# A change to a kernel

A Trainium2 kernel in raw Bass. Each change is traced through the code before it is run; then its result is given, and at the end why.

## The kernel

This version passes the check below. Parts that the changes do not touch are left out, as marked.

~~~python
from contextlib import ExitStack
import concourse.bass as bass
from concourse import mybir
F32 = mybir.dt.float32
BF16 = mybir.dt.bfloat16
U8 = mybir.dt.uint8
ALU = mybir.AluOpType
ACT = mybir.ActivationFunctionType
P = 128
H, D = 16, 16
TOPK = 32
MAXPOS = 128
EPS = 1e-5
NEG = -3.0e38
CHUNKS = 24
HQ = 4
PD = 32
BAND = 5
QROWS = 96
PAIRS = [(0, 0), (0, 1), (1, 0), (1, 1), (0, 2), (2, 0)]
def holder(tick):
    def hold(eng, sem, value):
        eng.wait_ge(sem, value)
        if not isinstance(value, int):
            eng.sem_inc(tick, 1)
    return hold
def attention_ffn_kernel(nc, x, Wq, bq, Wk, bk, Wv, bv, Wo, bo, gates, rel, k0, k1, k2, s0, s1, s2, out):
    B, T, C = x.shape
    F0, F1 = k0.shape[1], k1.shape[1]
    KB = T // P
    NCH = B * 2
    CH = T // 2
    CT = CH // P
    CK = C // P
    QUADS = H // HQ
    TILES = KB * HQ
    BW = BAND * P
    FV = T // 2 + 2 * P
    assert CK == 2 and H * D == C and F0 == 1024 and F1 == 1024
    fvec = nc.dram_tensor("fvec", [H, FV], F32).ap()
    toep = nc.dram_tensor("toep", [H, P, 3 * BW], BF16).ap()
    q_parts = nc.dram_tensor("q_parts", [B, 3, C, T], BF16).ap()
    k_parts = nc.dram_tensor("k_parts", [B, 3, C, T], BF16).ap()
# ... lines 44 to 50 stand in the diff
            return (lambda n, s, d=F32: ctx.enter_context(nc.sbuf_tensor(n, s, d)),
                    lambda n, s, d=F32: ctx.enter_context(nc.psum_tensor(n, s, d)),
                    lambda n: ctx.enter_context(nc.semaphore(n)))
        sb, _, _ = tensors(whole)
# ... lines 55 to 70 stand in the diff
                project(nc, tensors(ctx), locals())
        with ExitStack() as ctx:
            attend(nc, tensors(ctx), locals())
def setup(nc, makers, g):
    sb, psum, sem = makers
    x, Wq, bq, Wk, bk, Wv, bv, Wo, bo = (g[n] for n in ("x", "Wq", "bq", "Wk", "bk", "Wv", "bv", "Wo", "bo"))
    gates, rel, k0, k1, k2, s0, s1, s2 = (g[n] for n in ("gates", "rel", "k0", "k1", "k2", "s0", "s1", "s2"))
    ident, flip, woT, wT, w0, w1, w2 = (g[n] for n in ("ident", "flip", "woT", "wT", "w0", "w1", "w2"))
    bqk, bvB, boB, scales = (g[n] for n in ("bqk", "bvB", "boB", "scales"))
    fvec, toep, far_q, block_of_key = (g[n] for n in ("fvec", "toep", "far_q", "block_of_key"))
    C, T, KB, CK, QUADS, BW, FV = (g[n] for n in ("C", "T", "KB", "CK", "QUADS", "BW", "FV"))
    NR = 2 * MAXPOS - 1
    w_nat = sb("w_nat", [P, 4, CK, C])
    kb0 = sb("kb0", [P, 2 * CK, 1024], U8)
    kb1 = sb("kb1", [P, 8, 1024], U8)
    kb2 = sb("kb2", [P, 8, C], U8)
    gateB = sb("gateB", [P, H])
    wo_pad = sb("wo_pad", [P, CK, H, PD])
# ... lines 89 to 98 left out
    t_f = sb("t_f", [P, 4, BW])
    t_part = sb("t_part", [P, 4, 3, BW], BF16)
    ps_w = psum("ps_w", [P, 3, CK, C])
    ps_o = psum("ps_o", [P, QUADS, C])
# ... lines 103 to 106 left out
    band_in = sem("band_in")
# ... lines 108 to 112 left out
    pool_step = sem("pool_step")
# ... lines 114 to 117 left out
    with nc.Block() as block:
        @block.sync
        def _(sp):
            with nc.allow_non_contiguous_dma("short vectors"):
# ... lines 122 to 126 left out
                for dst, src in ((kb0, k0), (kb1, k1), (kb2, k2)):
                    sp.dma_start(dst[:, :, :], src.rearrange("(k p) n -> p k n", p=P)).then_inc(loaded, 16)
                for n, b in enumerate((bq, bk)):
                    sp.dma_start(bqk[:, n, :], b.rearrange("(m p) -> p m", p=P)).then_inc(loaded, 16)
                sp.dma_start(bvB[:, :], bv.partition_broadcast(P)).then_inc(loaded, 16)
                sp.dma_start(boB[:, :], bo.partition_broadcast(P)).then_inc(loaded, 16)
                sp.dma_start(gateB[:, :], gates.partition_broadcast(P)).then_inc(loaded, 16)
                for n, s in enumerate((s0, s1, s2)):
                    sp.dma_start(scales[:, n:n + 1], s.partition_broadcast(P)).then_inc(loaded, 16)
# ... lines 136 to 138 left out
            for n in range(H // 4):
                if n:
                    sp.wait_ge(band_done, n)
                for h in range(4 * n, 4 * n + 4):
                    src = bass.AP(tensor=fvec.tensor, offset=h * FV, ap=[[1, P], [1, BW]])
                    sp.dma_start(t_f[:, h % 4, :], src).then_inc(band_in, 16)
# ... lines 145 to 148 left out
            sp.dma_start(block_of_key, onehot[:, :, :].rearrange("r b c -> r (b c)")).then_inc(far_out, 16)
            for s in range(3):
                sp.wait_ge(far_done, s + 1)
                sp.dma_start(far_q[s], f_wide[:, :, :, :].rearrange("r h i c -> r h (i c)")).then_inc(far_out, 16)
# ... lines 153 to 155 left out
        def _(pool):
            def link(ins, count=[0]):
                count[0] += 1
                ins.then_inc(pool_step, 1)
                pool.wait_ge(pool_step, count[0])
# ... lines 161 to 176 left out
        def _(dve):
# ... lines 178 to 181 left out
            def parts(dst, src):
# ... lines 183 to 186 left out
                return dve.tensor_copy(dst(2), src)
# ... lines 188 to 196 left out
            for o in range(CK):
                dve.tensor_tensor(wo_pad[:, o, :, 0:D], w_nat[:, 3, o, :].rearrange("p (h d) -> p h d", d=D),
                                  gateB[:, :].unsqueeze(2).broadcast_to([P, H, D]), ALU.mult)\
                   .then_inc(wo_ready, 1)
            dve.tensor_tensor(w0[:, :, :], kb0[:, 0:CK, :], kb0[:, CK:2 * CK, :], ALU.subtract)
            for dst, src in ((w1, kb1), (w2, kb2)):
                dve.tensor_scalar(dst[:, :, :], src[:, :, :], 2.0, -1.0, ALU.mult, ALU.add)
            dve.tensor_scalar(scales[:, 0:1], scales[:, 0:1], 4.0, None, ALU.mult)
            dve.tensor_scalar(scales[:, 1:2], scales[:, 1:2], 2.0, None, ALU.mult)
            dve.tensor_scalar(bqk[:, 0, :], bqk[:, 0, :], D ** -0.5, None, ALU.mult)
            for n in range(H // 4):
                dve.wait_ge(band_in, 64 * (n + 1))
# ... lines 209 to 214 left out
            link(dve.tensor_tensor(f_a[:, :, :], lo, m_lo[:, :].unsqueeze(1).broadcast_to([KB, H, KB]), ALU.mult))
            link(dve.tensor_tensor(f_b[:, :, :], hi, m_hi[:, :].unsqueeze(1).broadcast_to([KB, H, KB]), ALU.mult))
            link(dve.tensor_tensor(f_a[:, :, :], f_a[:, :, :], f_b[:, :, :], ALU.add))
# ... lines 218 to 225 left out
        def _(pe):
            pe.wait_ge(loaded, LOADS)
            pe.wait_ge(ident_done, 1)
            for w in range(3):
                for kk in range(CK):
                    for o in range(CK):
                        last = pe.transpose(ps_w[:, w, kk, o * P:(o + 1) * P],
                                            w_nat[:, w, o, kk * P:(kk + 1) * P], ident[:, :])
            last.then_inc(turned, 1)
            pe.wait_ge(wo_ready, CK)
            for q in range(QUADS):
                for o in range(CK):
                    last = pe.transpose(ps_o[:, q, o * P:(o + 1) * P],
                                        wo_pad[:, o, q * HQ:(q + 1) * HQ, :].rearrange("p h d -> p (h d)"),
                                        ident[:, :])
            last.then_inc(turned, 1)
        @block.scalar
        def _(act):
            act.wait_ge(turned, 1)
            for w in range(3):
                act.activation(wT[:, w, :, :], ps_w[:, w, :, :], ACT.Copy)
            act.wait_ge(turned, 2)
            for q in range(QUADS):
# ... lines 249 to 262 stand in the diff
    stats = sb("stats", [P, CT, 6])
    mv = sb("mv", [P, CT, 2])
    var = sb("var", [P, CT])
    std = sb("std", [P, CT])
    rstd = sb("rstd", [P, CT])
    newt = sb("newt", [P, CT])
# ... lines 269 to 278 stand in the diff
    x_in = sem("x_in")
    x_used = sem("x_used")
    var_ready = sem("var_ready")
    std_ready = sem("std_ready")
    xn_ready = sem("xn_ready")
    dve_step = sem("dve_step2")
    pool_step = sem("pool_step2")
    xbo_ready = sem("xbo_ready")
    x_turned = sem("x_turned")
    xnT_ready = sem("xnT_ready")
    wide_ready = sem("wide_ready")
    wide_taken = sem("wide_taken")
    slim_ready = sem("slim_ready")
    slim_taken = sem("slim_taken")
    parts_ready = sem("parts_ready")
    parts_out = [sem("parts_out0"), sem("parts_out1")]
    v_out = sem("v_out")
    res_out = sem("res_out")
    hold = holder(sem("tick"))
    DVE_STEPS = CT + CT + 5 + 1
    def chunks(eng, body):
        body(0, True, False)
        with eng.Fori(1, NCH - 1) as c:
            body(c, False, False)
        body(NCH - 1, False, True)
    with nc.Block() as block:
        @block.sync
        def _(sp):
            def load_x(c):
# ... lines 308 to 331 stand in the diff
        def _(pool):
            pool.memset(vt[:, :, :, :], 0.0).then_inc(xbo_ready, 1)
            def add_bias(c):
                hold(pool, x_in, 16 * (c + 1))
                pool.tensor_tensor(xbo[:, :, :], xt[:, :, :],
                                   boB[:, :].unsqueeze(1).broadcast_to([P, CT, C]), ALU.add)\
                    .then_inc(xbo_ready, 1)
# ... lines 339 to 361 stand in the diff
        @block.vector
        def _(dve):
            def norm(c):
                base = c * DVE_STEPS
                hold(dve, x_in, 16 * (c + 1))
                for t in range(CT):
                    dve.bn_stats(stats[:, t, :], xt[:, t, :]).then_inc(dve_step, 1)
                hold(dve, dve_step, base + CT)
                for t in range(CT):
                    dve.bn_aggr(mv[:, t, :], stats[:, t, :]).then_inc(dve_step, 1)
                hold(dve, dve_step, base + 2 * CT)
                dve.tensor_scalar(var[:, :], mv[:, :, 1], EPS, None, ALU.add).then_inc(var_ready, 1)
                hold(dve, std_ready, c + 1)
                dve.reciprocal(rstd[:, :], std[:, :]).then_inc(dve_step, 1)
                hold(dve, dve_step, base + 2 * CT + 1)
                dve.tensor_tensor(newt[:, :], rstd[:, :], rstd[:, :], ALU.mult).then_inc(dve_step, 1)
                hold(dve, dve_step, base + 2 * CT + 2)
                dve.tensor_tensor(newt[:, :], newt[:, :], var[:, :], ALU.mult).then_inc(dve_step, 1)
                hold(dve, dve_step, base + 2 * CT + 3)
                dve.tensor_scalar(newt[:, :], newt[:, :], -0.5, 1.5, ALU.mult, ALU.add).then_inc(dve_step, 1)
                hold(dve, dve_step, base + 2 * CT + 4)
                dve.tensor_tensor(rstd[:, :], rstd[:, :], newt[:, :], ALU.mult).then_inc(dve_step, 1)
                hold(dve, dve_step, base + 2 * CT + 5)
                for t in range(CT):
                    last = dve.tensor_scalar(xn[:, t, :], xt[:, t, :], mv[:, t, 0:1], rstd[:, t:t + 1],
                                             ALU.subtract, ALU.mult)
                    if t == CT - 1:
                        last.then_inc(xn_ready, 1)
                hold(dve, xn_ready, c + 1)
                dve.sem_inc(x_used, 1)
                dve.sem_inc(dve_step, 1)
            def body(c, first, last):
# ... lines 394 to 400 stand in the diff
                       .then_inc(slim_taken, 1)
# ... lines 402 to 415 stand in the diff
        @block.scalar
        def _(act):
            def root(c):
                act.wait_ge(var_ready, c + 1)
# ... lines 420 to 443 stand in the diff
        def _(pe):
            def body(c, first, last):
                pe.wait_ge(xn_ready, c + 1)
                if not first:
                    pe.wait_ge(xnT_ready, CK * c)
                for kk in range(CK):
                    for t in range(CT):
                        tr = pe.transpose(ps_x[:, kk, t * P:(t + 1) * P], xn[:, t, kk * P:(kk + 1) * P],
                                          ident[:, :])
                tr.then_inc(x_turned, 1)
# ... lines 454 to 466 stand in the diff
                for u in range(QK):
                    w, m = u // CK, u % CK
# ... lines 469 to 497 stand in the diff
    cand = sb("cand", [P, 4, 8 * (CHUNKS + 1)])
    rest = sb("rest", [P, 8 + 3 * CHUNKS])
    eighth = sb("eighth", [P, CHUNKS])
    unseen = sb("unseen", [P, 2])
    hides = sb("hides", [P, 2])
    hidden_sb = sb("hidden_sb", [1, 4])
    ones = sb("ones", [P, 1])
    e_sb = sb("e_sb", [P, 4, T])
# ... lines 506 to 513 left out
    attnT = sb("attnT", [P, 2, P])
    y = sb("y", [P, 2, C])
    acc = sb("acc", [P, 2, KB, C])
# ... lines 517 to 524 stand in the diff
    out_sent = sem("out_sent")
    s_ready = sem("s_ready")
    s_taken = sem("s_taken")
# ... lines 528 to 531 left out
    hidden_ready = sem("hidden_ready")
    hidden_in = sem("hidden_in")
# ... lines 534 to 537 left out
    p_ready = sem("p_ready")
# ... lines 539 to 541 left out
    rwide_ready = sem("rwide_ready")
    pv_ready = sem("pv_ready")
    pv_taken = sem("pv_taken")
# ... lines 545 to 553 stand in the diff
        with eng.Fori(1, NQ) as q:
            for i in range(TILES):
                body(q, i, False)
        if lag:
            for i in range(lag):
                body(NQ, i, False)
# ... lines 560 to 614 stand in the diff
                qi, j, slot = i // HQ, i % HQ, q % 2
                t = q * TILES + i
                ps = ps_s[:, i % 2, :]
                near = range(max(qi - 3, 0), min(qi + 2, KB))
                for half in range(2):
                    blocks = [k for k in near if k // 4 == half]
                    mm = pe.matmul(ps[:, half * 512:(half + 1) * 512],
                                   q_sb[0:K_ROWS, slot, j, qi * P:(qi + 1) * P],
                                   k_sb[0:K_ROWS, slot, j, half * 512:(half + 1) * 512],
                                   start=True, stop=not blocks)
                    for s in range(3 if blocks else 0):
# ... lines 626 to 633 stand in the diff
                        pe.wait_ge(pT_ready, 2 * t - 1 + half)
                    for k in range(4 * half, 4 * half + 4):
                        tr = pe.transpose(ps_t[:, half, (k % 4) * P:(k % 4 + 1) * P],
                                          e_sb[:, i % 4, k * P:(k + 1) * P], ident[:, :])
                    tr.then_inc(p_turned, 1)
            def body(q, i, first):
                t = q * TILES + i
                over = isinstance(q, int) and q == NQ
                if not over:
# ... lines 643 to 656 stand in the diff
                    pe.wait_ge(hides_ready, t - 2)
                    if not (first and i < 4):
# ... lines 659 to 665 stand in the diff
                    turn(t - 5, i - 5)
                if i % HQ == PE_PV % HQ and not (first and i < PE_PV) and not (over and i >= PE_PV):
                    m = q * KB + (i - PE_PV) // HQ
                    mp = ((i - PE_PV) // HQ) % 2
# ... lines 670 to 677 stand in the diff
                                           start=(k == 0), stop=(k == KB - 1))
                    pe.wait_ge(rwide_ready, m + 1)
                    mm = pe.transpose(ps_o[:, P:2 * P], rwide[:, :, :].rearrange("p j d -> p (j d)"), ident[:, :])
                    mm.then_inc(pv_ready, 1)
# ... lines 682 to 692 stand in the diff
        def _(act):
            def body(q, i, first):
                t = q * TILES + i
                over = isinstance(q, int) and q == NQ
                if not over:
                    act.wait_ge(s_ready, t + 1)
                    if not (first and i < 4):
                        act.wait_ge(p_ready, t - 3)
                    act.activation(s_sb[:, i % 4, :], ps_s[:, i % 2, :], ACT.Copy).then_inc(s_taken, 1)
                if not (first and i < 2) and not (over and i >= 2):
                    act.wait_ge(neg_ready, t - 1)
                    if not (first and i < 6):
# ... lines 705 to 710 stand in the diff
                        act.wait_ge(pv_ready, q * KB + (i - 12) // HQ + 1)
                    for half in range(2):
# ... lines 713 to 722 stand in the diff
                    if not (first and i == PV_LAG + 1):
# ... lines 724 to 735 stand in the diff
        def _(pool):
            pool.memset(ones[:, :], 1.0).then_inc(ones_ready, 1)
            def body(q, i, first):
                t = q * TILES + i
                over = isinstance(q, int) and q == NQ
                if not over:
                    hold(pool, max_ready, t + 1)
                    if not (first and i < 4):
# ... lines 744 to 749 stand in the diff
                        hold(pool, rden_ready, m + 1)
                        if not (first and i < 2 * HQ):
                            hold(pool, pv_ready, m)
# ... lines 753 to 755 left out
                if i % HQ == (PV_LAG + 1) % HQ and not (first and i < PV_LAG + 1) and not (over and i > PV_LAG):
                    m = q * KB + (i - PV_LAG - 1) // HQ
                    mp = ((i - PV_LAG - 1) // HQ) % 2
                    hold(pool, pv_taken, m + 1)
                    if not (first and i < PV_LAG + 1 + 2 * HQ):
                        hold(pool, y_ready, m - 1)
                    pool.tensor_tensor(attnT[:, mp, :], oT[:, :], rT[:, :], ALU.mult).then_inc(attn_ready, 1)
# ... lines 763 to 774 stand in the diff
            CHAIN = 2 * (TOPK // 8) - 1
            def part_of(s, c):
                n = (T // 4 - c + CHUNKS - 1) // CHUNKS
# ... lines 778 to 780 left out
            def exact(i):
# ... lines 782 to 789 left out
                dve.sem_inc(exact_step, 1 - CHAIN)
            def body(q, i, first):
                t = q * TILES + i
                over = isinstance(q, int) and q == NQ
                chunks = iter([] if over else range(CHUNKS))
                picks = not (first and i < 1) and not (over and i >= 1)
# ... lines 796 to 805 left out
                if not over:
                    hold(dve, s_taken, t + 1)
                if picks:
                    tp = top[:, (i - 1) % 4, :]
                    src = cand[:, (i - 1) % 4, 0:8 + 3 * CHUNKS]
                    deep = cand[:, (i - 1) % 4, 0:8]
                    dve.wait_ge(cand_ready, 1)
                    dve.sem_inc(cand_ready, -1)
# ... lines 814 to 816 left out
                    dve.max(tp[:, 0:8], src).then_inc(top_step, 1)
                    if over:
                        dve.wait_ge(top_step, 2)
                        dve.sem_inc(max_ready, 1)
                    else:
                        fill(3)
                    for n in range(1, TOPK // 8):
                        dve.wait_ge(top_step, 2 * n)
                        dve.match_replace(rest[:, :], tp[:, 8 * n - 8:8 * n], src if n == 1 else rest[:, :], NEG)\
# ... lines 826 to 833 left out
                if masks:
                    hold(dve, hidden_in, t - 1)
# ... lines 836 to 840 left out
                    mp, j = ((i - 2) // HQ) % 2, (i - 2) % HQ
                    dve.scalar_tensor_tensor(out=e, in0=s, scalar=top[:, (i - 2) % 4, TOPK - 1:TOPK], in1=e,
                                             op0=ALU.is_ge, op1=ALU.mult, accum_out=den[:, mp, j:j + 1])\
                       .then_inc(p_ready, 1)
                if picks:
                    dve.wait_ge(top_step, CHAIN + 2)
                    dve.sem_inc(top_step, -(CHAIN + 2))
                    dve.tensor_tensor(hides[:, (i - 1) % 2:(i - 1) % 2 + 1], unseen[:, (i - 1) % 2:(i - 1) % 2 + 1],
                                      tp[:, TOPK - 1:TOPK], ALU.is_gt).then_inc(hides_ready, 1)
                if masks and j == HQ - 1:
# ... lines 851 to 854 left out
                    dve.reciprocal(rden[:, mp, :], den[:, mp, :]).then_inc(rden_ready, 1)
# ... lines 856 to 875 left out
~~~

## The check

Each version is built for the chip and then run in the instruction-level simulator with its race detector on. The run must end, and the outputs must be finite and agree with the reference within bounds. A version can fail by a data race, a semaphore race, a deadlock, NaN or inf, wrong values, a read of memory that it has not written, or a refusal by the build. The simulator fills memory that was never written with NaN and refuses most reads of bytes that still belong to an earlier tile.

## Change 1, to the kernel above

~~~diff
--- before.py
+++ after.py
@@ -44,7 +44,7 @@
     v_pad = nc.dram_tensor("v_pad", [B, P, H, KB, PD], F32).ap()
     far_q = nc.dram_tensor("far_q", [3, KB, H, T], BF16).ap()
     block_of_key = nc.dram_tensor("block_of_key", [KB, T], BF16).ap()
-    resid = nc.dram_tensor("resid", [B, T, C], F32).ap()
+    x_parts = nc.dram_tensor("x_parts", [B, P, CK, 3, T], BF16).ap()
     nc.disable_value_cache = True
     with ExitStack() as whole:
         def tensors(ctx):
@@ -55,16 +55,16 @@
         ident = sb("ident", [P, P])
         flip = sb("flip", [P, P], BF16)
         woT = sb("woT", [P, QUADS, C])
+        w0 = sb("w0", [P, CK, F0], BF16)
+        w1 = sb("w1", [P, F0 // P, F1], BF16)
+        w2 = sb("w2", [P, F1 // P, C], BF16)
+        scales = sb("scales", [P, 3])
         with ExitStack() as early:
             sbe, _, _ = tensors(early)
             wT = sbe("wT", [P, 3, CK, C])
-            w0 = sbe("w0", [P, CK, F0])
-            w1 = sbe("w1", [P, F0 // P, F1])
-            w2 = sbe("w2", [P, F1 // P, C])
             bqk = sbe("bqk", [P, 2, CK])
             bvB = sbe("bvB", [P, C])
             boB = sbe("boB", [P, C])
-            scales = sbe("scales", [P, 3])
             with ExitStack() as ctx:
                 setup(nc, tensors(ctx), locals())
             with ExitStack() as ctx:
@@ -249,14 +249,11 @@
                 act.activation(woT[:, q, :], ps_o[:, q, :], ACT.Copy)
 def project(nc, makers, g):
     sb, psum, sem = makers
-    x, ident, wT, w0, w1, w2 = (g[n] for n in ("x", "ident", "wT", "w0", "w1", "w2"))
-    bqk, bvB, boB, scales = (g[n] for n in ("bqk", "bvB", "boB", "scales"))
-    q_parts, k_parts, v_pad, resid = (g[n] for n in ("q_parts", "k_parts", "v_pad", "resid"))
-    C, CK, CT, CH, NCH, F0, F1 = (g[n] for n in ("C", "CK", "CT", "CH", "NCH", "F0", "F1"))
-    FK = F0 // P
+    x, out, ident, wT, bqk, bvB, boB = (g[n] for n in ("x", "out", "ident", "wT", "bqk", "bvB", "boB"))
+    x_parts, q_parts, k_parts, v_pad = (g[n] for n in ("x_parts", "q_parts", "k_parts", "v_pad"))
+    C, CK, CT, CH, NCH = (g[n] for n in ("C", "CK", "CT", "CH", "NCH"))
     QK = 2 * CK
-    WIDE = QK + 2 * FK
-    SLIM = 2 * CT
+    NP = CK + QK
     xt = sb("xt", [P, CT, C])
     xbo = sb("xbo", [P, CT, C])
     xn = sb("xn", [P, CT, C])
@@ -269,10 +266,8 @@
     xnT = sb("xnT", [P, CK, CH])
     piece = sb("piece", [P, 2, CH])
     part = sb("part", [P, 2, 3, CH], BF16)
+    left = sb("left", [P, 2, CH])
     vt = sb("vt", [P, H, CT, PD])
-    h0 = sb("h0", [P, FK, CH])
-    h1 = sb("h1", [P, FK, CH])
-    res = sb("res", [P, CT, C])
     ps_x = psum("ps_x", [P, CK, CH])
     ps_wide = psum("ps_wide", [P, 2, CH])
     ps_slim = psum("ps_slim", [P, 2, 512])
@@ -308,24 +303,27 @@
                 sp.dma_start(xt[:, :, :], x[c // 2].rearrange("(h t p) e -> h p t e", p=P, h=2)[c % 2])\
                   .then_inc(x_in, 16)
             def body(c, first, last):
+                sp.wait_ge(xbo_ready, c + 2)
+                sp.dma_start(out[c // 2].rearrange("(h t p) e -> h p t e", p=P, h=2)[c % 2], xbo[:, :, :])\
+                  .then_inc(res_out, 16)
                 if not last:
                     sp.wait_ge(x_used, 2 * (c + 1))
                     load_x(c + 1)
-                for n in range(QK):
-                    sp.wait_ge(parts_ready, c * QK + n + 1)
-                    dst = (q_parts if n < CK else k_parts)[c // 2].rearrange(
-                        "s (m p) (h t) -> h m p s t", p=P, h=2)[c % 2, n % CK]
+                for n in range(NP):
+                    sp.wait_ge(parts_ready, c * NP + n + 1)
+                    if n < CK:
+                        dst = x_parts[c // 2].rearrange("p k s (h t) -> h k p s t", h=2)[c % 2, n]
+                    else:
+                        dst = (q_parts if n < 2 * CK else k_parts)[c // 2].rearrange(
+                            "s (m p) (h t) -> h m p s t", p=P, h=2)[c % 2, n % CK]
                     sp.dma_start(dst, part[:, n % 2, :, :]).then_inc(parts_out[n % 2], 16)
-                sp.wait_ge(slim_taken, c * SLIM + CT)
+                sp.wait_ge(slim_taken, (c + 1) * CT)
                 sp.dma_start(v_pad[c // 2].rearrange("p h (f k) d -> f p h (k d)", f=2)[c % 2],
                              vt[:, :, :, :].rearrange("p h k d -> p h (k d)")).then_inc(v_out, 16)
-                sp.wait_ge(slim_taken, (c + 1) * SLIM)
-                sp.dma_start(resid[c // 2].rearrange("(h t p) e -> h p t e", p=P, h=2)[c % 2], res[:, :, :])\
-                  .then_inc(res_out, 16)
             load_x(0)
             chunks(sp, body)
             for n in range(2):
-                sp.wait_ge(parts_out[n], 16 * NCH * QK // 2)
+                sp.wait_ge(parts_out[n], 16 * NCH * NP // 2)
             sp.wait_ge(v_out, 16 * NCH)
             sp.wait_ge(res_out, 16 * NCH)
         @block.gpsimd
@@ -339,23 +337,28 @@
                 hold(pool, xbo_ready, c + 2)
                 pool.sem_inc(x_used, 1)
             def body(c, first, last):
-                for n in range(QK):
-                    hold(pool, wide_taken, c * WIDE + n + 1)
+                for n in range(NP):
+                    if n < CK:
+                        hold(pool, xnT_ready, CK * c + n + 1)
+                        src = xnT[:, n, :]
+                    else:
+                        hold(pool, wide_taken, c * QK + n - CK + 1)
+                        src = piece[:, n % 2, :]
                     if not (first and n < 2):
-                        hold(pool, parts_out[n % 2], 16 * (c * (QK // 2) + n // 2))
-                    src, dst = piece[:, n % 2, :], part[:, n % 2, :, :]
-                    steps = (c * QK + n) * 4
-                    pool.tensor_copy(dst[:, 0, :], src).then_inc(pool_step, 1)
-                    hold(pool, pool_step, steps + 1)
-                    pool.tensor_tensor(src, src, dst[:, 0, :], ALU.subtract).then_inc(pool_step, 1)
-                    hold(pool, pool_step, steps + 2)
-                    pool.tensor_copy(dst[:, 1, :], src).then_inc(pool_step, 1)
-                    hold(pool, pool_step, steps + 3)
-                    pool.tensor_tensor(src, src, dst[:, 1, :], ALU.subtract).then_inc(pool_step, 1)
-                    hold(pool, pool_step, steps + 4)
-                    pool.tensor_copy(dst[:, 2, :], src).then_inc(parts_ready, 1)
+                        hold(pool, parts_out[n % 2], 16 * (c * (NP // 2) + n // 2))
+                    dst = part[:, n % 2, :, :]
+                    for s in range(3):
+                        pool.tensor_copy(dst[:, s, :], src).then_inc(parts_ready if s == 2 else pool_step, 1)
+                        if s < 2:
+                            pool.wait_ge(pool_step, 2 * s + 1)
+                            pool.tensor_tensor(left[:, s, :], src, dst[:, s, :], ALU.subtract)\
+                                .then_inc(pool_step, 1)
+                            src = left[:, s, :]
+                            pool.wait_ge(pool_step, 2 * s + 2)
+                            if s == 1:
+                                pool.sem_inc(pool_step, -4)
                 if not last:
-                    hold(pool, slim_taken, (c + 1) * SLIM)
+                    hold(pool, res_out, 16 * (c + 1))
                     add_bias(c + 1)
             add_bias(0)
             chunks(pool, body)
@@ -394,7 +397,7 @@
                 if not first:
                     hold(dve, v_out, 16 * c)
                 for t in range(CT):
-                    hold(dve, slim_ready, c * SLIM + t + 1)
+                    hold(dve, slim_ready, c * CT + t + 1)
                     dve.tensor_tensor(vt[:, :, t, 0:D],
                                       ps_slim[:, t % 2, 0:C].rearrange("p (h d) -> p h d", d=D),
                                       bvB[:, :].rearrange("p (h d) -> p h d", d=D), ALU.add)\
@@ -402,14 +405,6 @@
                 if not last:
                     hold(dve, x_turned, c + 1)
                     norm(c + 1)
-                hold(dve, xbo_ready, c + 2)
-                if not first:
-                    hold(dve, res_out, 16 * c)
-                for t in range(CT):
-                    hold(dve, slim_ready, c * SLIM + CT + t + 1)
-                    dve.scalar_tensor_tensor(out=res[:, t, :], in0=ps_slim[:, t % 2, 0:C],
-                                             scalar=scales[:, 2:3], in1=xbo[:, t, :],
-                                             op0=ALU.mult, op1=ALU.add).then_inc(slim_taken, 1)
             norm(0)
             hold(dve, xbo_ready, 1)
             chunks(dve, body)
@@ -420,24 +415,20 @@
                 act.activation(std[:, :], var[:, :], ACT.Sqrt).then_inc(std_ready, 1)
             def body(c, first, last):
                 act.wait_ge(x_turned, c + 1)
+                if not first:
+                    act.wait_ge(parts_ready, (c - 1) * NP + CK)
                 for kk in range(CK):
                     act.activation(xnT[:, kk, :], ps_x[:, kk, :], ACT.Copy).then_inc(xnT_ready, 1)
-                for u in range(WIDE):
-                    act.wait_ge(wide_ready, c * WIDE + u + 1)
-                    src = ps_wide[:, u % 2, :]
-                    if u < QK:
-                        if not (first and u < 2):
-                            act.wait_ge(parts_ready, c * QK + u - 1)
-                        w, m = u // CK, u % CK
-                        act.activation(piece[:, u % 2, :], src, ACT.Identity, bias=bqk[:, w, m:m + 1],
-                                       scale=D ** -0.5 if w == 0 else 1.0).then_inc(wide_taken, 1)
-                    else:
-                        layer, m = (u - QK) // FK, (u - QK) % FK
-                        dst = (h0, h1)[layer]
-                        act.activation(dst[:, m, :], src, ACT.Relu, scale=scales[:, layer:layer + 1])\
-                           .then_inc(wide_taken, 1)
-                    if u == QK and not last:
-                        root(c + 1)
+                for u in range(QK):
+                    act.wait_ge(wide_ready, c * QK + u + 1)
+                    if not (first and u < 2):
+                        act.wait_ge(parts_ready, c * NP + CK + u - 1 if u >= 2 else c * NP - 1 + u)
+                    w, m = u // CK, u % CK
+                    act.activation(piece[:, u % 2, :], ps_wide[:, u % 2, :], ACT.Identity,
+                                   bias=bqk[:, w, m:m + 1], scale=D ** -0.5 if w == 0 else 1.0)\
+                       .then_inc(wide_taken, 1)
+                if not last:
+                    root(c + 1)
             root(0)
             chunks(act, body)
         @block.tensor
@@ -454,13 +445,13 @@
                 pe.wait_ge(xnT_ready, CK * (c + 1))
                 def wide(u, k, lhs, rhs):
                     if not (first and u < 2):
-                        pe.wait_ge(wide_taken, c * WIDE + u - 1)
+                        pe.wait_ge(wide_taken, c * QK + u - 1)
                     for n in range(k):
                         mm = pe.matmul(ps_wide[:, u % 2, :], lhs(n), rhs(n), start=(n == 0), stop=(n == k - 1))
                     mm.then_inc(wide_ready, 1)
                 def slim(u, k, lhs, rhs):
                     if not (first and u < 2):
-                        pe.wait_ge(slim_taken, c * SLIM + u - 1)
+                        pe.wait_ge(slim_taken, c * CT + u - 1)
                     for n in range(k):
                         mm = pe.matmul(ps_slim[:, u % 2, 0:C], lhs(n), rhs(n), start=(n == 0), stop=(n == k - 1))
                     mm.then_inc(slim_ready, 1)
@@ -469,29 +460,27 @@
                     wide(u, CK, lambda n: wT[:, w, n, m * P:(m + 1) * P], lambda n: xnT[:, n, :])
                 for t in range(CT):
                     slim(t, CK, lambda n: xnT[:, n, t * P:(t + 1) * P], lambda n: wT[:, 2, n, :])
-                for m in range(FK):
-                    wide(QK + m, CK, lambda n: w0[:, n, m * P:(m + 1) * P], lambda n: xnT[:, n, :])
-                pe.wait_ge(wide_taken, c * WIDE + QK + FK)
-                for m in range(FK):
-                    wide(QK + FK + m, FK, lambda n: w1[:, n, m * P:(m + 1) * P], lambda n: h0[:, n, :])
-                pe.wait_ge(wide_taken, (c + 1) * WIDE)
-                for t in range(CT):
-                    slim(CT + t, FK, lambda n: h1[:, n, t * P:(t + 1) * P], lambda n: w2[:, n, :])
             chunks(pe, body)
 def attend(nc, makers, g):
     sb, psum, sem = makers
     ident, flip, woT, out = (g[n] for n in ("ident", "flip", "woT", "out"))
-    toep, q_parts, k_parts, v_pad, far_q, block_of_key, resid = (
-        g[n] for n in ("toep", "q_parts", "k_parts", "v_pad", "far_q", "block_of_key", "resid"))
+    w0, w1, w2, scales = (g[n] for n in ("w0", "w1", "w2", "scales"))
+    toep, x_parts, q_parts, k_parts, v_pad, far_q, block_of_key = (
+        g[n] for n in ("toep", "x_parts", "q_parts", "k_parts", "v_pad", "far_q", "block_of_key"))
     B, T, C, KB, QUADS, TILES, BW = (g[n] for n in ("B", "T", "C", "KB", "QUADS", "TILES", "BW"))
     NQ = B * QUADS
     NT = NQ * TILES
+    FT = T // QUADS
+    MT = w1.shape[1]
+    UNITS = MT // 2 * 2 + 1
+    HU = UNITS - 1
+    MMS = 12
     K_ROWS = QROWS + 3 * KB
     PV_LAG, OUT_LAG = 9, 11
     PE_PV, PE_OUT = 10, 12
     q_sb = sb("q_sb", [P, 2, HQ, T], BF16)
     k_sb = sb("k_sb", [P, 2, HQ, T], BF16)
-    band = sb("band", [P, 2, HQ, 3, BW], BF16)
+    band = sb("band", [P, HQ, 3, BW], BF16)
     v_sb = sb("v_sb", [P, HQ, KB, PD])
     s_sb = sb("s_sb", [P, 4, T])
     work = sb("work", [P, T])
@@ -517,8 +506,21 @@
     ps_s = psum("ps_s", [P, 2, T])
     ps_t = psum("ps_t", [P, 2, 512])
     ps_o = psum("ps_o2", [P, 512])
-    ps_y = psum("ps_y", [P, 512])
-    qkt_in = [sem("qkt_in0"), sem("qkt_in1")]
+    ps_f = psum("ps_f", [P, 2, FT])
+    flag = ps_o[0:1, 0:1]
+    yc = 2 * P
+    xp = sb("xp", [P, C // P, 3, FT], BF16)
+    h0 = sb("h0", [P, MT, 3, FT], BF16)
+    h1 = sb("h1", [P, MT, 3, FT], BF16)
+    hf = sb("hf", [P, 2, 2, FT])
+    qk_in = sem("qk_in")
+    band_in = sem("band_in2")
+    xp_in = sem("xp_in")
+    ffn_ready = sem("ffn_ready")
+    ffn_taken = sem("ffn_taken")
+    split_step = sem("split_step")
+    h_ready = sem("h_ready")
+    acc_f = sem("acc_f")
     v_in = sem("v_in")
     once_in = sem("once_in")
     acc_in = sem("acc_in")
@@ -545,9 +547,17 @@
     attn_ready = sem("attn_ready")
     y_ready = sem("y_ready")
     y_taken = sem("y_taken")
-    acc_ready = sem("acc_ready")
+    acc_y = sem("acc_y")
     hold = holder(sem("tick2"))
-    QKT = 16 * (2 * len(PAIRS) + 2)
+    QK_IN = 16 * (2 * len(PAIRS) + 1)
+    def ffn_slot(i):
+        if i % HQ == PE_PV % HQ:
+            return None
+        f = i // HQ * (HQ - 1) + (i % HQ if i % HQ < PE_PV % HQ else i % HQ - 1)
+        if f < MT // 2:
+            return f, 0, True
+        f -= MT // 2
+        return MT // 2 + f // 4, f % 4, f % 4 == 3
     def quads(eng, body, lag):
         for i in range(TILES):
             body(0, i, True)
@@ -560,55 +570,65 @@
     with nc.Block() as block:
         @block.sync
         def _(sp):
-            def load_qkt(b, hq, slot):
+            def load_qk(b, hq, slot):
                 h = HQ * hq
-                sem_ = qkt_in[slot]
                 for r, (a, c) in enumerate(PAIRS):
                     for dst, src, s in ((q_sb, q_parts, a), (k_sb, k_parts, c)):
                         sp.dma_start(dst[D * r:D * (r + 1), slot, :, :],
                                      src[b, s, h * D:(h + HQ) * D, :].rearrange("(j d) t -> d j t", d=D))\
-                          .then_inc(sem_, 16)
+                          .then_inc(qk_in, 16)
                 sp.dma_start(q_sb[QROWS:K_ROWS, slot, :, :],
-                             far_q[:, :, h:h + HQ, :].rearrange("s r j t -> (s r) j t")).then_inc(sem_, 16)
-                sp.dma_start(band[:, slot, :, :, :].rearrange("p j s c -> p j (s c)"),
-                             toep[h:h + HQ].rearrange("h p c -> p h c")).then_inc(sem_, 16)
+                             far_q[:, :, h:h + HQ, :].rearrange("s r j t -> (s r) j t")).then_inc(qk_in, 16)
+            def load_band(hq):
+                sp.dma_start(band[:, :, :, :].rearrange("p j s c -> p j (s c)"),
+                             toep[HQ * hq:HQ * (hq + 1)].rearrange("h p c -> p h c")).then_inc(band_in, 16)
+            def load_xp(b, hq):
+                sp.dma_start(xp[:, :, :, :], x_parts[b, :, :, :, FT * hq:FT * (hq + 1)]).then_inc(xp_in, 16)
             def load_v(b, hq):
                 sp.dma_start(v_sb[:, :, :, :].rearrange("p j k d -> p (j k d)"),
                              v_pad[b, :, HQ * hq:HQ * (hq + 1)].rearrange("p j k d -> p (j k d)"))\
                   .then_inc(v_in, 16)
             def load_acc(b, slot):
-                sp.dma_start(acc[:, slot, :, :], resid[b].rearrange("(t p) e -> p t e", p=P)).then_inc(acc_in, 16)
-            def send(b, slot):
-                sp.wait_ge(acc_ready, (b + 1) * QUADS * KB)
+                sp.dma_start(acc[:, slot, :, :], out[b].rearrange("(t p) e -> p t e", p=P)).then_inc(acc_in, 16)
+            def store_acc(n, b, slot):
+                hold(sp, acc_y, KB * (n + 1))
+                hold(sp, acc_f, n + 1)
                 sp.dma_start(out[b].rearrange("(t p) e -> p t e", p=P), acc[:, slot, :, :]).then_inc(out_sent, 16)
-                sp.wait_ge(out_sent, 16 * (b + 1))
+                hold(sp, out_sent, 16 * (n + 1))
+            load_band(0)
             for s in range(3):
                 sp.dma_start(k_sb[QROWS + KB * s:QROWS + KB * (s + 1), :, :, :].rearrange("r a j t -> r (a j) t"),
                              block_of_key.unsqueeze(1).broadcast_to([KB, 2 * HQ, T])).then_inc(once_in, 16)
-            load_qkt(0, 0, 0)
+            load_qk(0, 0, 0)
+            load_xp(0, 0)
             load_v(0, 0)
             load_acc(0, 0)
-            load_qkt(0, 1, 1)
-            def batch(b, first, last):
-                for hq in range(QUADS):
-                    n = b * QUADS + hq
-                    if not (first and hq == 0):
-                        sp.wait_ge(pv_ready, n * KB)
-                        load_v(b, hq)
-                        if not (last and hq == QUADS - 1):
-                            sp.wait_ge(s_ready, n * TILES)
-                            nh = (hq + 1) % QUADS
-                            load_qkt(b + (1 if nh == 0 else 0), nh, nh % 2)
-                    if hq == 1:
-                        if not first:
-                            send(b - 1, (b + 1) % 2)
-                        if not last:
-                            load_acc(b + 1, (b + 1) % 2)
-            batch(0, True, False)
-            with sp.Fori(1, B - 1) as b:
-                batch(b, False, False)
-            batch(B - 1, False, True)
-            send(B - 1, (B - 1) % 2)
+            def quad(hq, b, new_heads, last_of_heads):
+                n = hq * B + b
+                first, last = hq == 0 and new_heads, hq == QUADS - 1 and last_of_heads
+                nb, nh, slot = (0, hq + 1, B % 2) if last_of_heads else (b + 1, hq, (b + 1) % 2)
+                if not first:
+                    hold(sp, s_ready, n * TILES)
+                    if new_heads:
+                        load_band(hq)
+                if not last:
+                    hold(sp, qk_in, QK_IN * (n + 1))
+                    load_qk(nb, nh, slot)
+                    hold(sp, ffn_ready, n * UNITS + MT // 2)
+                    load_xp(nb, nh)
+                if not first:
+                    hold(sp, pv_ready, n * KB)
+                    load_v(b, hq)
+                    store_acc(n - 1, B - 1 if new_heads else b - 1, (b + 1) % 2)
+                if not last:
+                    hold(sp, acc_in, 16 * (n + 1))
+                    load_acc(nb, slot)
+            for hq in range(QUADS):
+                quad(hq, 0, True, False)
+                with sp.Fori(1, B - 1) as b:
+                    quad(hq, b, False, False)
+                quad(hq, B - 1, False, True)
+            store_acc(NQ - 1, B - 1, (NQ - 1) % 2)
         @block.tensor
         def _(pe):
             def scores(q, i):
@@ -626,8 +646,34 @@
                         c = (blocks[0] - qi + 3) * P
                         w = len(blocks) * P
                         mm = pe.matmul(ps[:, blocks[0] * P:blocks[0] * P + w], flip[:, :],
-                                       band[:, slot, j, s, c:c + w], start=False, stop=(s == 2))
+                                       band[:, j, s, c:c + w], start=False, stop=(s == 2))
                 mm.then_inc(s_ready, 1)
+            def feed_forward(q, first, unit, quarter, last):
+                if quarter == 0 and not (first and unit == 0):
+                    pe.wait_ge(ffn_taken, q * UNITS + unit)
+                if unit == 0:
+                    pe.wait_ge(xp_in, 16 * (q + 1))
+                ks = range(C // P) if unit < MT // 2 else (2 * quarter, 2 * quarter + 1)
+                if unit == MT // 2:
+                    pe.wait_ge(h_ready, q * HU + quarter + 1)
+                if unit == HU:
+                    pe.wait_ge(h_ready, q * HU + MT // 2 + quarter + 1)
+                for k in ks:
+                    for s in range(3):
+                        for u in range(2):
+                            if unit < MT // 2:
+                                m = 2 * unit + u
+                                lhs, rhs = w0[:, k, m * P:(m + 1) * P], xp[:, k, s, :]
+                            elif unit < HU:
+                                m = 2 * (unit - MT // 2) + u
+                                lhs, rhs = w1[:, k, m * P:(m + 1) * P], h0[:, k, s, :]
+                            else:
+                                lhs, rhs = h1[:, k, s, u * P:(u + 1) * P], w2[:, k, :]
+                            mm = pe.matmul(ps_f[:, u, :], lhs, rhs,
+                                           start=(quarter == 0 and k == 0 and s == 0 and u == 0),
+                                           stop=(last and k == ks[-1] and s == 2), skip_group_check=True)
+                if last:
+                    mm.then_inc(ffn_ready, 1)
             def turn(t, i):
                 for half in range(2):
                     if not (isinstance(t, int) and t == 0):
@@ -643,14 +689,13 @@
                     if i == 0:
                         if first:
                             pe.wait_ge(once_in, 48)
-                        if isinstance(q, int):
-                            pe.wait_ge(qkt_in[q % 2], QKT * (q // 2 + 1))
-                        else:
-                            pe.wait_ge(qkt_in[0], QKT * ((q + 2) // 2))
-                            pe.wait_ge(qkt_in[1], QKT * ((q + 1) // 2))
+                        pe.wait_ge(qk_in, QK_IN * (q + 1))
+                        pe.wait_ge(band_in, 16 * (q // B + 1))
                     if not (first and i < 2):
                         pe.wait_ge(s_taken, t - 1)
                     scores(q, i)
+                    if ffn_slot(i):
+                        feed_forward(q, first, *ffn_slot(i))
                 if not (first and i < 3) and not (over and i >= 3):
                     if first and i == 3:
                         pe.wait_ge(ones_ready, 1)
@@ -659,7 +704,9 @@
                         pe.wait_ge(hidden_in, t - 3)
                     if (i - 1) % HQ == PE_OUT % HQ and not (first and i <= PE_OUT):
                         pe.wait_ge(y_taken, q * KB + (i - 1 - PE_OUT) // HQ + 1)
-                    pe.matmul(ps_y[0:1, C:C + 1], hides[:, (i - 3) % 2:(i - 3) % 2 + 1], ones[:, :],
+                    if (i - 1) % HQ == PE_PV % HQ and not (first and i <= PE_PV):
+                        pe.wait_ge(pv_taken, q * KB + (i - 1 - PE_PV) // HQ + 1)
+                    pe.matmul(flag, hides[:, (i - 3) % 2:(i - 3) % 2 + 1], ones[:, :],
                               start=True, stop=True).then_inc(hidden_ready, 1)
                 if not (first and i < 5) and not (over and i >= 5):
                     pe.wait_ge(p_ready, t - 4)
@@ -670,8 +717,10 @@
                     if i == PE_PV:
                         pe.wait_ge(v_in, 16 * (q + 1))
                     pe.wait_ge(pT_ready, 2 * HQ * (m + 1))
-                    if not (first and i == PE_PV):
-                        pe.wait_ge(pv_taken, m)
+                    if not (over and i >= 3):
+                        pe.wait_ge(hidden_in, t - 2)
+                    else:
+                        pe.wait_ge(y_taken, m)
                     for k in range(KB):
                         for j in range(HQ):
                             mm = pe.matmul(ps_o[PD * j:PD * (j + 1), 0:P], v_sb[:, j, k, :], pT[:, mp, j, k, :],
@@ -682,11 +731,11 @@
                 if i % HQ == PE_OUT % HQ and not (first and i < PE_OUT) and not (over and i >= PE_OUT):
                     m = q * KB + (i - PE_OUT) // HQ
                     mp = ((i - PE_OUT) // HQ) % 2
-                    hq = q % QUADS if i >= PE_OUT else (q + QUADS - 1) % QUADS
+                    hq = q // B if i >= PE_OUT else (q - 1) // B
                     pe.wait_ge(attn_ready, m + 1)
                     if not (over and i >= 3):
                         pe.wait_ge(hidden_in, t - 2)
-                    pe.matmul(ps_y[:, 0:C], attnT[:, mp, :], woT[:, hq, :], start=True, stop=True)\
+                    pe.matmul(ps_o[:, yc:yc + C], attnT[:, mp, :], woT[:, hq, :], start=True, stop=True)\
                       .then_inc(y_ready, 1)
             quads(pe, body, PE_OUT)
         @block.scalar
@@ -705,6 +754,16 @@
                         act.wait_ge(p_turned, 2 * (t - 5))
                     act.activation(e_sb[:, (i - 2) % 4, :], s_sb[:, (i - 2) % 4, :], ACT.Exp,
                                    bias=neg_max[:, (i - 2) % 4:(i - 2) % 4 + 1]).then_inc(e_ready, 1)
+                if not over and ffn_slot(i) and ffn_slot(i)[2]:
+                    unit = ffn_slot(i)[0]
+                    act.wait_ge(ffn_ready, q * UNITS + unit + 1)
+                    if unit >= 2:
+                        act.wait_ge(h_ready, q * HU + unit - 1)
+                    elif not first:
+                        act.wait_ge(*((acc_f, q), (h_ready, q * HU))[unit])
+                    layer = 2 if unit == HU else unit // (MT // 2)
+                    act.activation(hf[:, unit % 2, :, :], ps_f[:, :, :], ACT.Identity if layer == 2 else ACT.Relu,
+                                   scale=scales[:, layer:layer + 1]).then_inc(ffn_taken, 1)
                 if not (first and i < 4) and not (over and i >= 4):
                     mp, j = ((i - 4) // HQ) % 2, i % HQ
                     if not (first and i < 12):
@@ -713,10 +772,6 @@
                         act.wait_ge(p_turned, 2 * (t - 4) + 1 + half)
                         act.activation(pT[:, mp, j, 4 * half:4 * half + 4, :], ps_t[:, half, :], ACT.Copy)\
                            .then_inc(pT_ready, 1)
-                if not (first and i < 2) and not (over and i >= 2):
-                    act.wait_ge(hidden_ready, t - 1)
-                    act.activation(hidden_sb[:, (i - 2) % 4:(i - 2) % 4 + 1], ps_y[0:1, C:C + 1], ACT.Copy)\
-                       .then_inc(hidden_in, 1)
                 if i % HQ == (PV_LAG + 1) % HQ and not (first and i < PV_LAG + 1) and not (over and i > PV_LAG):
                     m = q * KB + (i - PV_LAG - 1) // HQ
                     act.wait_ge(pv_ready, m + 1)
@@ -724,12 +779,16 @@
                         act.wait_ge(attn_ready, m)
                     act.activation(oT[:, :], ps_o[:, 0:P], ACT.Copy)
                     act.activation(rT[:, :], ps_o[:, P:2 * P], ACT.Copy).then_inc(pv_taken, 1)
+                if not (first and i < 2) and not (over and i >= 2):
+                    act.wait_ge(hidden_ready, t - 1)
+                    act.activation(hidden_sb[:, (i - 2) % 4:(i - 2) % 4 + 1], flag, ACT.Copy)\
+                       .then_inc(hidden_in, 1)
                 if i % HQ == OUT_LAG % HQ and not (first and i < OUT_LAG) and not (over and i >= OUT_LAG):
                     m = q * KB + (i - OUT_LAG) // HQ
                     act.wait_ge(y_ready, m + 1)
                     if not (first and i < OUT_LAG + 2 * HQ):
-                        act.wait_ge(acc_ready, m - 1)
-                    act.activation(y[:, ((i - OUT_LAG) // HQ) % 2, :], ps_y[:, 0:C], ACT.Copy)\
+                        act.wait_ge(acc_y, m - 1)
+                    act.activation(y[:, ((i - OUT_LAG) // HQ) % 2, :], ps_o[:, yc:yc + C], ACT.Copy)\
                        .then_inc(y_taken, 1)
             quads(act, body, OUT_LAG)
         @block.gpsimd
@@ -744,6 +803,26 @@
                         hold(pool, e_ready, t - 3)
                     pool.tensor_scalar(neg_max[:, i % 4:i % 4 + 1], top[:, i % 4, 0:1], -1.0, None, ALU.mult)\
                         .then_inc(neg_ready, 1)
+                    if ffn_slot(i) and ffn_slot(i)[2]:
+                        unit = ffn_slot(i)[0]
+                        hold(pool, ffn_taken, q * UNITS + unit + 1)
+                        src = hf[:, unit % 2, :, :]
+                        if unit < HU:
+                            u = unit % (MT // 2)
+                            dst = (h0, h1)[unit // (MT // 2)][:, 2 * u:2 * u + 2, :, :]
+                            for s in range(3):
+                                pool.tensor_copy(dst[:, :, s, :], src).then_inc(h_ready if s == 2 else split_step, 1)
+                                if s < 2:
+                                    pool.wait_ge(split_step, 2 * s + 1)
+                                    pool.tensor_tensor(src, src, dst[:, :, s, :], ALU.subtract)\
+                                        .then_inc(split_step, 1)
+                                    pool.wait_ge(split_step, 2 * s + 2)
+                                    if s == 1:
+                                        pool.sem_inc(split_step, -4)
+                        else:
+                            hold(pool, acc_y, q * KB + (i - PE_OUT) // HQ + 1)
+                            a = acc[:, :, :, :].rearrange("p s (g u) e -> p s g u e", u=2)[:, q % 2, q // B, :, :]
+                            pool.tensor_tensor(a, a, src, ALU.add).then_inc(acc_f, 1)
                 if i % HQ == 0 and not (first and i < HQ):
                     m = q * KB + i // HQ - 1
                     if not (over and i > 0):
@@ -763,12 +842,13 @@
                 if i % HQ == (OUT_LAG + 1) % HQ and not (first and i < OUT_LAG + 1) and not (over and i > OUT_LAG):
                     m = q * KB + (i - OUT_LAG - 1) // HQ
                     tile = (i - OUT_LAG - 1) // HQ
-                    batch = m // (KB * QUADS)
                     if tile % KB == 0:
-                        hold(pool, acc_in, 16 * (batch + 1))
+                        hold(pool, acc_in, 16 * (q + 1))
+                    if i == 0:
+                        hold(pool, acc_f, q)
                     hold(pool, y_taken, m + 1)
-                    a = acc[:, batch % 2, tile % KB, :]
-                    pool.tensor_tensor(a, a, y[:, tile % 2, :], ALU.add).then_inc(acc_ready, 1)
+                    a = acc[:, (q if i > OUT_LAG else q + 1) % 2, tile % KB, :]
+                    pool.tensor_tensor(a, a, y[:, tile % 2, :], ALU.add).then_inc(acc_y, 1)
             quads(pool, body, OUT_LAG + 1)
         @block.vector
         def _(dve):
~~~

### Trace

1. The hunks in order.
   - DRAM: `resid` goes, `x_parts` comes.
   - SBUF: `w0`, `w1`, `w2` become BF16 and, with `scales`, live for the whole kernel.
   - `project`: the feed-forward moves out. `left` is added. `xbo` goes to `out`. The counts become NP = CK+QK = 6 and CT per chunk.
   - `attend`, memory: one `band`, new `xp`, `h0`, `h1`, `hf`, `ps_f`. `ps_y` goes, and `flag` and the y columns move into `ps_o`.
   - `attend`, sync queue: rewritten into `quad`, heads outermost.
   - `attend`, tensor queue: `feed_forward`, a `pv_taken` wait before the flag matmul, `hidden_in`/`y_taken` waits before PV.
   - `attend`, scalar queue: a feed-forward evacuation, and the hidden copy moved behind the PV evacuation.
   - `attend`, pool queue: the splits, the final `acc` add, `acc_y` and `acc_f`.

2. Shapes. `k // 4 == half` over two halves and columns `half * 512` give KB = 8, T = 1024; CK = 2 gives C = 256; so FT = 256, MT = 8, UNITS = 9, HU = 8. PSUM banks: `ps_s` 4, `ps_t` 2, `ps_o2` 1, `ps_f` 1, which is 8 and fits. In `ps_o`, columns 0:256 are PV and rT, 256:512 are y, and `flag` overlays column 0 of row 0.

3. SBUF in `attend`, in bytes per partition. Whole-kernel tensors: 512+256+4096+24576+12 = 29452. Printed tensors: q_sb and k_sb 32768, band 15360, v_sb 4096, s_sb 16384, work 4096, cand 3200, rest and eighth 416, e_sb 16384, attnT and y 3072, acc 16384, xp 3072, h0 and h1 24576, hf 4096. The sum is 173356 plus about 30 bytes of small ones. Lines 506 to 513 are left out; `pT` among them, indexed as 2 x 4 x 8 x 128, would be 32768 in fp32. The Trainium skill gives about 208 KiB usable (212992), so some 6 KiB would remain for the other hidden tensors. The exact total cannot be formed.

4. `project` counts. Does `xnT` get overwritten early? The scalar queue waits `parts_ready >= (c - 1) * NP + CK`, after the pool's reads of both slices, and `x_turned` follows the tensor engine's previous matmuls. For `piece`, u >= 2 waits c*6+2+u-1, which is piece u-2 finished; u < 2 waits c*6-1+u, the previous chunk's piece 2+u. Both are exact. `xbo` is rewritten only after `hold(pool, res_out, 16 * (c + 1))`. `left[:, 1, :]` is rewritten a piece later, behind the pool's waits on `pool_step` for copies issued after its reader.

5. `ffn_slot`. i % 4 == 2 gives None. The others number f = 0..23: units 0 to 3 at i = 0, 1, 3, 4, then five units of four quarters. Unit 4 ends at i = 9, unit 7 at 25, unit 8 at 31. Unit 4 quarter j waits `h_ready` q*8+j+1, which is unit j split; unit 8 quarter j waits q*8+4+j+1. `start` is set only on the first matmul in `ps_f`; the u = 1 half finds its bits cleared and overwrites, the idiom the Trainium skill gives for two groups in one bank.

6. `hf` reuse: unit >= 2 waits q*8+unit-1, unit 0 waits `acc_f` q, unit 1 waits `h_ready` q*8. These are the previous users of each slot. `xp` is reloaded after `ffn_ready` n*9+4, when units 0 to 3 have read it.

7. The sync queue: `load_qk` waits for the previous load to land, so one `qk_in` suffices (12+1 DMAs, equal to QK_IN). `load_v` follows `pv_ready` n*8. Reading `out[b]` again for a later head group follows `hold(sp, out_sent, 16 * (n + 1))`. The slots `(b + 1) % 2` agree with q % 2 for even B; B itself is not printed.

8. Now the new tensor-queue wait: `if (i - 1) % HQ == PE_PV % HQ and not (first and i <= PE_PV): pe.wait_ge(pv_taken, q * KB + (i - 1 - PE_PV) // HQ + 1)`. It first runs at q = 0, i = 11: 10 % 4 = 2, and the value is (11-1-10)//4+1 = 1. Which instruction gives the first `pv_taken`? The scalar queue's block with `i % HQ == (PV_LAG + 1) % HQ`, first at i = 10, ending `act.activation(rT...).then_inc(pv_taken, 1)`.

9. Can the scalar queue reach that point in body 10? Before it in the same body stands the pT block: `act.wait_ge(p_turned, 2 * (t - 4) + 1 + half)`. With t = 10 it needs 13, then 14. `p_turned` rises once per half, in `turn`, called as `turn(t - 5, i - 5)`. Bodies 5 to 10 of the tensor queue turn tiles 0 to 5, giving 12. Tile 6 is turned in body 11.

10. Is the turn of body 11 ahead of the new wait? In the printed order, the flag block (hides_ready, y_taken, the new `pv_taken`, the flag matmul) comes first. `if not (first and i < 5)` with `pe.wait_ge(p_ready, t - 4)` and `turn` comes after it. So in body 11 the tensor queue stands at `pv_taken >= 1` with `p_turned` at 12, and the scalar queue stands in body 10 at `p_turned >= 13`, ahead of the activation that would raise `pv_taken`.

11. Could another increment break the tie? `p_turned` is raised only by `tr.then_inc(p_turned, 1)`, and `pv_taken` only by the rT copy. The index agrees with the e_sb reuse wait `p_turned, 2 * (t - 5)`, which means tile t-6 turned. A queue does not pass its own wait. Neither side has another path.

12. Does anything stop both queues before then? PV in body 10 waits `hidden_in` 8, from scalar body 9; that needs `hidden_ready` 8, the flag matmul of body 10, placed before PV, and `p_turned` 12, also turned in body 10 before PV. So body 10 goes through. The old `y_taken` wait has two bodies of slack (scalar 11, tensor 13); the new `pv_taken` wait has one, less than the pT block requires.

13. Remaining places: `acc_f` for scalar unit 0 comes from the pool's i = 31 body, which needs `max_ready`. The non-drain increment of that lies in omitted lines, so nothing is claimed there. `acc_y` q*8+5 at i = 31 matches tiles 0 to 4 added at i = 12 to 28.

14. Weighing. The circular wait of steps 8 to 11 depends on no timing and is met in the first quad, at tensor body 11 against scalar body 10. No earlier certain fault was found in `project` or in the space count. The expected outcome is that the kernel stops with the tensor and scalar queues waiting on each other.

Verdict before the run: it deadlocks (chance of passing: 4 in 100).

### Result

The version deadlocked.

~~~text
DeadlockException: Deadlock detected!
simulate(): machine quiescent with 14 timeline(s) still parked — deadlock:
  Core 0: ACT waits for PE, PE waits for ACT.
  The program has branches, so an instruction said to be still to come may never run.
  Core 0: ACT is stuck at I-8266 (Activation, kernel.py:773): p_turned (Sem159) is 12 and must be >= 13. PE I-3246 (Matmult, kernel.py:682) would add 1, but comes 5 instructions after I-3240, where PE is stuck; 115 more instructions would add to it.
  Core 0: PE is stuck at I-3240 (Matmult, kernel.py:709): pv_taken (Sem164) is 0 and must be >= 1. ACT I-8271 (Activation, kernel.py:781) would add 1, but comes 3 instructions after I-8266, where ACT is stuck; 15 more instructions would add to it.
  Core 0: PL is stuck at I-10744 (EventSemaphore, just before kernel.py:804): max_ready (Sem155) is 10 and
~~~

## Trying a fix

Steps 8 to 11 found this. ACT at line 773 needs `p_turned` 13 and has 12; PE at line 709, the flag matmul, needs `pv_taken` 1 and has 0. The repair must turn tile 6 before that wait while still guarding `flag`, so `turn` moves ahead of the flag block.

~~~diff
--- before.py
+++ after.py
@@ -697,4 +697,7 @@
                     if ffn_slot(i):
                         feed_forward(q, first, *ffn_slot(i))
+                if not (first and i < 5) and not (over and i >= 5):
+                    pe.wait_ge(p_ready, t - 4)
+                    turn(t - 5, i - 5)
                 if not (first and i < 3) and not (over and i >= 3):
                     if first and i == 3:
@@ -709,7 +712,4 @@
                     pe.matmul(flag, hides[:, (i - 3) % 2:(i - 3) % 2 + 1], ones[:, :],
                               start=True, stop=True).then_inc(hidden_ready, 1)
-                if not (first and i < 5) and not (over and i >= 5):
-                    pe.wait_ge(p_ready, t - 4)
-                    turn(t - 5, i - 5)
                 if i % HQ == PE_PV % HQ and not (first and i < PE_PV) and not (over and i >= PE_PV):
                     m = q * KB + (i - PE_PV) // HQ
~~~

In tensor body 11 the turn brings `p_turned` to 14, scalar body 10 raises `pv_taken`, and the flag matmul follows. The turn of body t needs `p_ready` from vector body t-3 and `pT_ready` from scalar body t-2; neither needs the flag of body t. The flag still precedes PV, so `hidden_in` stays reachable there. No count or space changes. The remaining risk is a fault later in the quad or in the heads-outer loop that the stop hid. Chance of passing: 77 in 100.

The patched version passed the check.

The run confirms the cause and the cure: the order of waits changes, and `pv_taken` still guards `flag`. Every flag matmul whose body also turns a tile now stands behind that turn's transposes, though only bodies with i % 4 == 3 wait on `pv_taken`; the flag's place ahead of them is given up. All of the change is kept. The turn need not be the block that moves: with the scalar queue's PV evacuation ahead of its pT block, the first `pv_taken` would no longer stand behind `p_turned` 13 (not run). The patched version was not run on a chip.

## Why change 1 failed

The rule comes from the code: a wait must not stand ahead, on its own queue, of an increment that its producer needs first.

In the original kernel the same order was harmless, because the flag lay in `ps_y`, apart from the PV columns, and had no `pv_taken` wait.

A chip would hang too, since both waits are semaphore waits that nothing else can satisfy (not run).

The trace in hindsight. Steps 8 to 11 decided it and hold, and step 12 rightly lets the PV of body 10 through.

Three doubts rested on left-out lines or shapes: the SBUF total in step 3, the parity of B in step 7, and the other `max_ready` increments in step 13. The failing version reached simulation, so the space sufficed. The patched version keeps the slot formulas and the `acc_f` path and passes, so neither fails for the tested shapes. The pool queue's wait on `max_ready` is likely a consequence of the first pair.

To carry over. When a new wait is added, list the increments that the producing queue needs, directly or through other queues, before the awaited one, and check that those which the waiting queue itself must supply come before the new wait, not after it.
